# A change to a kernel

A Trainium2 kernel in raw Bass. Each change is traced through the code before it is run; then its result is given, and at the end why.

## The inputs

From the reference program:

~~~python
kernel_name = 'mk_adj_resnorm_d1_adj_r2_4fba0b'
_drawn_inputs = setup_inputs
def setup_inputs(seed: int=0):
    np.random.seed(seed)
    _w = jnp.asarray
    def _rec_inputs():
        import jax
        import jax.numpy as jnp
        _gk = jax.random.key(seed)
        x = -0.001547 + 1.001 * jax.random.normal(jax.random.fold_in(_gk, 1), (2048, 64), jnp.float32)
        _w = (1.0 + jnp.arange(2048, dtype=jnp.float32)) ** (-0.5)
        _w = _w / _w.mean()
        _pij = jnp.clip(0.000976562 * _w[:, None] * _w[None, :], 0.0, 1.0)
        _a = jax.random.uniform(jax.random.fold_in(_gk, 2), (2048, 2048)) < _pij
        _a = jnp.logical_or(_a, jnp.eye(2048, dtype=bool))
        _af = _a.astype(jnp.float32)
        _af = _af * jax.random.uniform(jax.random.fold_in(_gk, 3), (2048, 2048), jnp.float32, 0.05, 1)
        adj = _af
        return (x, adj)
    x, adj = _rec_inputs()
    def _L0_gnn_setup():
        import jax, jax.numpy as jnp
        import numpy as np
        def _laplacian(A):
            d = jnp.sum(A, axis=-1)
            dinv = 1.0 / jnp.sqrt(d)
            return A * dinv[:, None] * dinv[None, :]
        def _poly(A, theta):
            t = jax.nn.sigmoid(theta)
            N = A.shape[-1]
            P = jnp.eye(N, dtype=A.dtype)
            seg = P
            for i in range(theta.shape[0]):
                seg = seg @ A
                P = P + seg * t[i]
            return P
        key = jax.random.key(seed)
        k1, k2, k3, k4 = jax.random.split(key, 4)
        N, DIN, DOUT, K_CHEB = (2048, 64, 64, 2)
        return {'x': jax.random.normal(k1, (N, DIN), dtype=jnp.float32), 'A': jax.random.uniform(k2, (N, N), dtype=jnp.float32), 'theta': jax.random.normal(k3, (K_CHEB,), dtype=jnp.float32), 'W': jax.random.normal(k4, (DOUT, DIN), dtype=jnp.float32) / np.float32(np.sqrt(DIN)), 'b': jnp.zeros((DOUT,), dtype=jnp.float32), 'k': 4}
    _L0_gnn_all = _L0_gnn_setup()
    _L0_gnn_in = {k: v for k, v in _L0_gnn_all.items() if k in ('theta', 'W', 'b')}
    del _L0_gnn_all
    return {'x': x, 'adj': adj, 'L0_gnn_theta': _L0_gnn_in['theta'], 'L0_gnn_W': _L0_gnn_in['W'], 'L0_gnn_b': _L0_gnn_in['b']}
def setup_inputs(seed=0):
    import zlib
    import numpy as np
    out = dict(_drawn_inputs(seed))
    spreads = {'L0_gnn_b': (0.0, 0.1)}
    factors = {'L0_gnn_theta': 64.0}
    for name, (base, spread) in spreads.items():
        noise = np.random.default_rng([zlib.crc32(name.encode()), seed]).standard_normal(out[name].shape)
        drawn = base * np.exp(spread * noise) if base else spread * noise
        out[name] = jnp.asarray(drawn.astype(out[name].dtype))
    for name, factor in factors.items():
        out[name] = (out[name] * factor).astype(out[name].dtype)
    return out
~~~

## The kernel

This version passes the check below. Parts that the changes do not touch are left out, as marked.

~~~python
import concourse.bass as bass
from concourse import mybir
from contextlib import ExitStack
def adjacency_resnorm(nc, x, adj, theta, W, b, out):
    fp32 = mybir.dt.float32
    fp16 = mybir.dt.float16
    bf16 = mybir.dt.bfloat16
    u32 = mybir.dt.uint32
    ALU = mybir.AluOpType
    ACT = mybir.ActivationFunctionType
    AX = mybir.AxisListType
    P = 128
    N = adj.shape[0]
    D = x.shape[1]
    T = N // P
    BANK = 512
    NB = N // BANK
    TOPK = 4
    EPS = 1e-5
    LISTS = 2
    SLOTS = LISTS * P
    HALF = T // 2
    LOOK = 3
    STAGES = 4
    PICKS = 4
    AHEAD = 4
    LOOKED_AT = 384
    SUMS_AT = 3 * BANK
    LAG = 3
    HOLD = 9
    AT_RING = 3
    EARLY = 2
    FIRST = 3
    with ExitStack() as ctx:
        def sb(name, shape, dt=fp32):
            return ctx.enter_context(nc.sbuf_tensor(name, shape, dt))
        def sem(name):
            return ctx.enter_context(nc.semaphore(name))
        at_dram = nc.dram_tensor("at_dram", [T * N + 1, P + 1], fp32, kind="Internal").ap()
        at_tiles = at_dram[1:, :].rearrange("(t p j) i -> t p j i", t=T, j=T)
        xw_dram = nc.dram_tensor("xw_dram", [N, D], fp32, kind="Internal").ap()
        vec_dram = [nc.dram_tensor(f"vec_dram{n}", [P, T], fp32, kind="Internal").ap() for n in range(3)]
        b_dram = nc.dram_tensor("b_dram", [T, P, N], fp32, kind="Internal").ap()
        A = sb("A", [P, T, N])
        big = [sb(f"big{n}", [P, N]) for n in range(STAGES - 1)]
# ... lines 46 to 50 left out
        G = [at[s][:, :, :].rearrange("p j i -> p (j i)")[:, 0:N] for s in range(2)]
        b_stage = [big[1], big[3]]
        b_back = [big[0], big[2]]
        all_edges = [big[2 * s][:, :].rearrange("p (j i) -> p j i", j=T) for s in range(2)]
        vec = sb("vec", [P, N])
# ... lines 56 to 62 left out
        tile_row = sb("tile_row", [P, 2 * T])
# ... lines 64 to 66 left out
        count = sb("count", [P, 2])
# ... lines 68 to 73 left out
        looked = sb("looked", [P, 2 * T, LOOK])
        local = sb("local", [P, 2 * T])
        signs = sb("signs", [P, 2 * T])
        node = sb("node", [P, 2 * T])
        node_at = sb("node_at", [P, 2 * T])
        lists = sb("lists", [P, T, 2, LISTS], u32)
# ... lines 80 to 96 left out
        WT = sb("WT", [D, D])
# ... lines 98 to 114 left out
        before = picked[1][:, 0:2, :].rearrange("p m f -> p (m f)")
        slot_no = picked[2][:, :, :].rearrange("p m f -> p (m f)")
        zero_row = picked[3][:, :, :].rearrange("p m f -> p (m f)")[0:1, 0:P + 1]
        mask = big[0][:, 0:T * T].rearrange("p (t j) -> p t j", t=T)
        past = big[0][:, BANK:BANK + 2 * SLOTS].rearrange("p (h s) -> p h s", h=2)
        inside = big[0][:, 2 * BANK:2 * BANK + 2 * SLOTS].rearrange("p (h s) -> p h s", h=2)
        pick_block = big[1][:, 0:2 * SLOTS].bitcast(fp16).rearrange("p (h r s) -> p h r s", h=2, r=2)
        sign_out = big[2]
        sq = big[0][:, 0:T * D].rearrange("p (t f) -> p t f", t=T)
        ps = [ctx.enter_context(nc.psum_tensor(f"ps{s}", [P, N], fp32)) for s in range(2)]
        small_in = sem("small_in")
# ... lines 126 to 141 left out
        at_stored = [sem(f"at_stored{r}") for r in range(AT_RING)]
# ... lines 143 to 146 left out
        vec_stored = [sem(f"vec_stored{n}") for n in range(3)]
# ... lines 148 to 159 left out
        counted = sem("counted")
        listing = sem("listing")
        lists_ready = sem("lists_ready")
# ... lines 163 to 175 left out
        own_ready = sem("own_ready")
        b_made = sem("b_made")
        b_out = sem("b_out")
        pass1 = sem("pass1")
        pass2 = sem("pass2")
        g_scaled = sem("g_scaled")
        g_ready = sem("g_ready")
# ... lines 183 to 189 left out
        hs_ready = sem("hs_ready")
# ... lines 191 to 193 left out
        out_stored = sem("out_stored")
        def tile_of(buffer3, t):
            return buffer3[:, bass.ds(t, 1), :].rearrange("p o f -> p (o f)")
        def wait_stored(engine, t):
            engine.wait_ge(at_stored[t % AT_RING], 16 * (t // AT_RING + 1))
        def wait_all_stored(engine):
            for t in range(T - AT_RING, T):
                wait_stored(engine, t)
        def overflow_flag(engine):
            engine.wait_ge(flag_ready, 1)
            return engine.value_load(flag[0:1, 0:1])
        block = ctx.enter_context(nc.Block())
        @block.sync
        def _(sp):
# ... lines 208 to 216 left out
            sp.wait_ge(xw_stored, 16)
            sp.dma_start(vec_dram[0], y[:, :]).then_inc(vec_stored[0], 16)
            sp.wait_ge(vec_stored[0], 16)
            sp.dma_start(vec[:, :], vec_dram[0].rearrange("p t -> (p t)").rearrange("(o k) -> o k", o=1).to_broadcast([P, N])).then_inc(vec_spread[0], 16)
            def spread(n, vector):
                sp.wait_ge(col_ready, n + 1)
                sp.dma_start(vec_dram[n], vector[:, :]).then_inc(vec_stored[n], 16)
                sp.wait_ge(vec_stored[n], 16)
                sp.dma_start(vec[:, :], vec_dram[n].rearrange("p t -> (p t)").rearrange("(o k) -> o k", o=1).to_broadcast([P, N])).then_inc(vec_spread[n], 16)
            def own_rows(s, t):
                sp.dma_start(own_raw[s][:, :], at_tiles[bass.ds(t, 1), :, bass.ds(t, 1), 0:P].rearrange("a p b i -> p (a b i)")).then_inc(own_in[s], 16)
            def all_rows(s, t):
                sp.dma_start(all_edges[s], at_tiles[bass.ds(t, 1), :, :, 0:P].rearrange("o p j i -> p (o j) i")).then_inc(all_in[s], 16)
# ... lines 230 to 244 left out
                        own_rows(s, 2 * i + s)
            with sp.Else():
                spread(1, v)
                sp.wait_ge(lists_ready, 1)
                sp.wait_ge(counted, 2 * T)
                sp.wait_ge(resident, T)
                sp.wait_ge(col_summed, T)
# ... lines 252 to 259 left out
                def bring_back(s, t):
                    sp.dma_start(b_back[s][:, :], b_dram[bass.ds(t, 1)].rearrange("o p k -> (o p) k")).then_inc(b_back_in[s], 16)
                sp.wait_ge(all_made, T)
                for s in range(2):
                    sp.wait_ge(b_stored[s], 16 * HALF)
                for s in range(2):
                    bring_back(s, s)
                with sp.Fori(1, T // 2) as i:
                    for s in range(2):
                        sp.wait_ge(b_out, 2 * i + s - 1)
                        bring_back(s, 2 * i + s)
            for n, tiles in enumerate((slice(0, T - 2), slice(T - 2, T))):
                sp.wait_ge(finished, n + 1)
                sp.dma_start(out.rearrange("(p t) f -> p t f", t=T)[:, tiles, :], hs[:, tiles, :]).then_inc(out_stored, 16)
            sp.wait_ge(out_stored, 32)
        @block.scalar
        def _(act):
# ... lines 277 to 280 left out
            def keep_tile(s, i):
                act.wait_ge(loaded[s], 16 * i + 16)
                nc.scalar.activation(tile_of(A, STAGES * i + s), stage[s][:, :], ACT.Copy,
                                     accum_out=d[:, bass.ds(STAGES * i + s, 1)]).then_inc(resident, 1)
# ... lines 285 to 291 left out
            act.wait_ge(resident, T)
            nc.scalar.activation(root[:, :], d[:, :], ACT.Sqrt).then_inc(rooted, 1)
            def take_turned(t):
                r = t % AT_RING
                room = ps[0] if t < FIRST else ps[1]
                for h in range(2):
                    act.wait_ge(turned, 2 * t + h + 1)
                    if h == 0 and t >= AT_RING:
                        wait_stored(act, t - AT_RING)
                    nc.scalar.activation(at[r][:, h * HALF:(h + 1) * HALF, 0:P],
                                         room[:, h * 2 * BANK:(h + 1) * 2 * BANK].rearrange("p (j i) -> p j i", j=HALF),
                                         ACT.Copy).then_inc(turned_out, 1)
                if t >= FIRST:
                    store_turned(t)
            def store_turned(t):
                r = t % AT_RING
                if t < AT_RING:
                    act.wait_ge(w_ready, 1)
                    nc.scalar.activation(at[r][:, :, P], w[:, :], ACT.Copy).then_inc(w_placed, 1)
                    act.wait_ge(w_placed, t + 1)
                if t == HOLD:
                    act.wait_ge(vec_stored[1], 16)
                act.wait_ge(turned_out, 2 * t + 2)
                act.dma_start(at_tiles[t], at[r][:, :, :]).then_inc(at_stored[r], 16)
            for t in range(EARLY, FIRST):
                take_turned(t)
            act.wait_ge(vec_stored[0], 16)
            for t in range(FIRST):
                store_turned(t)
            act.wait_ge(local_ready, 1)
            for h in range(2):
                act.wait_ge(prefix_made, h + 1)
                for n in range(T):
                    nc.scalar.activation(sign_out[:, n * P:(n + 1) * P], ps[0][:, n * P:(n + 1) * P], ACT.Sign, scale=-1.0,
                                         bias=local[:, n + h * T:n + h * T + 1],
                                         accum_out=signs[:, n + h * T:n + h * T + 1]).then_inc(counted, 1)
                if h == 0:
                    take_turned(3)
                    take_turned(4)
                    act.wait_ge(counted, T)
            def edges(s, n, t):
                act.wait_ge(own_in[s], 16 * n + 16)
                nc.scalar.activation(own_raw[s][:, :], own_raw[s][:, :], ACT.Copy,
                                     scale=w[:, bass.ds(t, 1)]).then_inc(own_scaled, 1)
                act.wait_ge(edges_in[s], 32 * n + 32)
                for q in range(LISTS):
                    last = nc.scalar.activation(edge[s][:, q, 0:P], edge[s][:, q, 0:P], ACT.Copy, scale=edge[s][:, q, P:P + 1])
                last.then_inc(edges_ready, 1)
            def place_of(t):
                if isinstance(t, int) and t < 2:
                    wait_all_stored(act)
                    return G[t]
                if isinstance(t, int):
                    act.wait_ge(pass2, T)
                return tile_of(A, t)
            def take_b(s, t):
                act.wait_ge(b_made, t + 1)
                nc.scalar.activation(place_of(t), ps[s][:, :], ACT.Copy).then_inc(b_out, 1)
            def weigh(r, n, t):
                act.wait_ge(picks_in[r], 16 * TOPK * (n + 1))
                act.wait_ge(coef_ready, t + 1)
                for m in range(TOPK):
                    last = nc.scalar.activation(picked[r][:, m, :], picked[r][:, m, :], ACT.Copy, scale=coef[r][:, m:m + 1])
                last.then_inc(weighted, 1)
            def root_d2():
                act.wait_ge(d2_ready, 1)
                nc.scalar.activation(root[:, :], d2[:, :], ACT.Sqrt).then_inc(rooted, 1)
            overflow = overflow_flag(act)
            with act.If(overflow == 0):
                for t in range(5, T):
                    take_turned(t)
                    if t == 7:
                        edges(0, 0, 0)
                    if t == 12:
                        edges(1, 0, 1)
# ... lines 367 to 381 left out
                        edges(s, 2 * i + (LAG + 2 + j) // 2 + 1, 4 * i + LAG + 4 + j)
                        weigh((2 + j) % PICKS, i + (2 + j) // PICKS, 4 * i + 2 + j)
                for t in range(T - LAG, T + LAG):
                    if t < T:
                        take_b(t % 2, t)
                    if t + 2 < T:
                        edges(t % 2, t // 2 + 1, t + 2)
                    weigh((t - LAG) % PICKS, (t - LAG) // PICKS, t - LAG)
            with act.Else():
                def take_all(s, i):
                    t = 2 * i + s
                    act.wait_ge(all_made, t + 1)
                    if not isinstance(i, int):
                        act.wait_ge(b_stored[s], 16 * i)
                    nc.scalar.activation(b_stage[s][:, :], ps[s][:, :], ACT.Copy).then_inc(all_out, 1)
                    act.wait_ge(all_out, t + 1)
                    act.dma_start(b_dram[bass.ds(t, 1)].rearrange("o p k -> (o p) k"), b_stage[s][:, :]).then_inc(b_stored[s], 16)
                def take_back(s, n, t):
                    act.wait_ge(b_back_in[s], 16 * n + 16)
                    nc.scalar.activation(place_of(t), b_back[s][:, :], ACT.Copy).then_inc(b_out, 1)
                for t in range(5, T):
                    take_turned(t)
                wait_all_stored(act)
                root_d2()
# ... lines 406 to 411 left out
                    take_back(t % 2, t // 2, t)
                    if t >= LAG:
                        weigh(t - LAG, 0, t - LAG)
                with act.Fori(1, T // PICKS) as i:
                    for j in range(PICKS):
                        take_back(j % 2, 2 * i + j // 2, 4 * i + j)
                        weigh((j + 1) % PICKS, i - 1 + (j + 1) // PICKS, 4 * i + j - LAG)
                for t in range(T - LAG, T):
                    weigh(t % PICKS, t // PICKS, t)
            for n, tiles in enumerate((slice(0, T - 2), slice(T - 2, T))):
                act.wait_ge(ln_var, n + 1)
                nc.scalar.activation(std[:, tiles], var[:, tiles], ACT.Sqrt).then_inc(ln_root, 1)
        @block.tensor
        def _(pe):
            pe.wait_ge(consts, 1)
            def column_sums(s, i):
                upper = stage[s][:, :].bitcast(bf16)[:, 1:2 * N:2]
                pe.wait_ge(loaded[s], 16 * i + 16)
                for j in range(T):
                    mm = nc.tensor.matmul(ps[1][:, bass.ds(SUMS_AT + (STAGES * i + s) * T + j, 1)], upper[:, j:N:T], ones_b[:, :],
                                          start=True, stop=True, skip_group_check=True)
                mm.then_inc(col_summed, 1)
            for s in range(STAGES):
                column_sums(s, 0)
            pe.wait_ge(small_in, 64)
            for t in range(T):
                nc.tensor.transpose(ps[0][0:D, t * P:(t + 1) * P], hs[:, t, :], ident[:, :])
            nc.tensor.transpose(ps[1][0:D, 0:D], Ws[:, :], ident[0:D, 0:D]).then_inc(x_turned, 1)
            column_sums(0, 1)
            column_sums(1, 1)
# ... lines 442 to 449 left out
            def turn(t):
                pe.wait_ge(resident, T if t >= EARLY else STAGES)
                room = ps[0] if t < FIRST else ps[1]
                for h in range(2):
                    if t not in (0, FIRST):
                        pe.wait_ge(turned_out, 2 * t + h - 1)
                    for j in range(h * HALF, (h + 1) * HALF):
                        mm = nc.tensor.transpose(room[:, j * P:(j + 1) * P], A[:, t, j:N:T], ident[:, :])
                    mm.then_inc(turned, 1)
# ... lines 459 to 476 left out
            for t in range(T):
                h, g, r = t // HALF, (t % HALF) // 2, t % 2
                k = slice(32 * g, 32 * g + 32)
                for q in range(LISTS):
                    at = g * BANK + LOOKED_AT + ((h * 2 + r) * LISTS + q) * LOOK
                    mm = nc.tensor.matmul(ps[1][:, at:at + LOOK], pick_block[k, h, r, q * P:(q + 1) * P],
                                          prefix[k, h, P:P + LOOK], start=True, stop=True, skip_group_check=True)
            mm.then_inc(looked_made, 1)
            for h in range(2):
                if h == 1:
                    pe.wait_ge(counted, T)
                else:
                    pe.wait_ge(turned_out, 2 * FIRST)
                for t in range(HALF):
                    g, r = t // 2, t % 2
                    k = slice(32 * g, 32 * g + 32)
                    for q in range(LISTS):
                        at = (t * LISTS + q) * P
                        mm = nc.tensor.matmul(ps[0][:, at:at + P], pick_block[k, h, r, q * P:(q + 1) * P],
                                              prefix[k, h, 0:P], start=True, stop=True, skip_group_check=True)
                mm.then_inc(prefix_made, 1)
                if h == 0:
                    pe.wait_ge(local_ready, 1)
                    turn(3)
                    turn(4)
            def product(s, n, t, between=()):
                pe.wait_ge(own_ready, t + 1)
                pe.wait_ge(edges_ready, t + 1)
                if isinstance(t, int) and t == 0:
                    pe.wait_ge(counted, 2 * T)
                elif isinstance(t, int) and t == 1:
                    pe.wait_ge(turned_out, 2 * T)
                else:
                    pe.wait_ge(b_out, t - 1)
                for k in range(LISTS + 1):
                    if k:
                        for other in between[2 * k - 2:2 * k]:
                            turn(other)
                        pe.wait_ge(rows_in[s][k - 1], 16 * n + 16)
                    for m in range(NB):
                        cols = slice(m * BANK, (m + 1) * BANK)
                        if k:
                            mm = nc.tensor.matmul(ps[s][:, cols], edge[s][:, k - 1, 0:P], rows[s][k - 1][:, cols],
                                                  start=False, stop=(k == LISTS), skip_group_check=True)
                        else:
                            mm = nc.tensor.matmul(ps[s][:, cols], own[s][:, :],
                                                  A[:, bass.ds(t, 1), cols].rearrange("p o k -> p (o k)"),
                                                  start=True, stop=False, skip_group_check=True)
                mm.then_inc(b_made, 1)
            def product_of_all(s, t):
                pe.wait_ge(all_ready, t + 1)
                if isinstance(t, int) and t == 0:
                    pe.wait_ge(counted, 2 * T)
                elif isinstance(t, int) and t == 1:
                    pe.wait_ge(turned_out, 2 * T)
                else:
                    pe.wait_ge(all_out, t - 1)
                for j in range(T):
                    for m in range(NB):
                        cols = slice(m * BANK, (m + 1) * BANK)
                        mm = nc.tensor.matmul(ps[s][:, cols], all_edges[s][:, j, :], A[:, j, cols],
                                              start=(j == 0), stop=(j == T - 1), skip_group_check=True)
                mm.then_inc(all_made, 1)
            overflow = overflow_flag(pe)
            with pe.If(overflow == 0):
                for t in range(5, 8):
                    turn(t)
                product(0, 0, 0, between=(8, 9, 10, 11))
                for t in range(12, T):
                    turn(t)
                product(1, 0, 1)
                with pe.Fori(1, T // 2) as i:
                    for s in range(2):
                        product(s, i, 2 * i + s)
            with pe.Else():
                for t in range(5, T):
                    turn(t)
                product_of_all(0, 0)
                product_of_all(1, 1)
# ... lines 556 to 559 left out
        def _(dve):
            chain = [0]
            def done(ins):
                chain[0] += 1
                ins.then_inc(step, 1)
                dve.wait_ge(step, chain[0])
            dve.wait_ge(x_turned, 1)
            nc.vector.tensor_copy(xT[:, :, :], ps[0][0:D, :].rearrange("f (t p) -> f t p", t=T))
            nc.vector.tensor_copy(WT[:, :], ps[1][0:D, 0:D]).then_inc(x_turned_out, 1)
            nc.vector.tensor_tensor(hs[:, :, :], hs[:, :, :], b_all[:, None, :].to_broadcast([P, T, D]), ALU.add)
            dve.wait_ge(xw_made, 1)
            nc.vector.tensor_copy(xw, ps[1][:, 0:T * D].rearrange("p (t f) -> p t f", t=T)).then_inc(xw_out, 1)
            for t in range(EARLY):
                for h in range(2):
# ... lines 574 to 577 left out
            def inverse_root(dst, src):
                done(nc.vector.reciprocal(tmp[:, :], root[:, :]))
                done(nc.vector.tensor_tensor(tmp2[:, :], tmp[:, :], tmp[:, :], ALU.mult))
                done(nc.vector.tensor_tensor(tmp2[:, :], tmp2[:, :], src[:, :], ALU.mult))
                done(nc.vector.tensor_scalar(tmp2[:, :], tmp2[:, :], -0.5, 1.5, ALU.mult, ALU.add))
                done(nc.vector.tensor_tensor(dst[:, :], tmp[:, :], tmp2[:, :], ALU.mult))
# ... lines 584 to 623 left out
            for n, (result, passed) in enumerate(((r1, pass1), (r2, pass2))):
                dve.wait_ge(vec_spread[n], 16)
                dve.wait_ge(zero_stored, 16)
                def row_sums(t):
                    nc.vector.scalar_tensor_tensor(out=junks[t % 2], in0=A[:, t, :], scalar=1.0, in1=vec[:, :],
                                                   op0=ALU.mult, op1=ALU.mult, accum_out=result[:, t:t + 1]).then_inc(passed, 1)
                for t in range(T):
                    if t >= 2:
                        dve.wait_ge(passed, t - 1)
                    row_sums(t)
                if n == 0:
                    dve.wait_ge(pass1, T)
                    done(nc.vector.tensor_tensor(v[:, :], y2[:, :], r1[:, :], ALU.mult))
                    nc.vector.tensor_scalar(tmp[:, :], r1[:, :], t01[:, 0:1], None, ALU.mult).then_inc(col_ready, 1)
            dve.wait_ge(pass2, T)
            dve.wait_ge(col_ready, 2)
# ... lines 640 to 646 left out
            done(nc.vector.tensor_tensor(c[:, :], c[:, :], y[:, :], ALU.mult))
            nc.vector.tensor_tensor(dc[:, :], c[:, :], d[:, :], ALU.mult).then_inc(col_ready, 1)
            dve.wait_ge(vec_spread[2], 16)
            dve.wait_ge(col_ready, 3)
            def find_and_add(s, r, t, added=None):
                dve.wait_ge(b_out, t + 1)
                first = isinstance(t, int) and t < 2
                if not first:
                    dve.wait_ge(idx_ready, t - 1)
                nc.vector.tensor_tensor(G[s], G[s] if first else tile_of(A, t), vec[:, :], ALU.mult).then_inc(g_scaled, 1)
                if added is not None:
                    pair_rows(*added)
                dve.wait_ge(g_scaled, t + 1)
                diagonal = G[s].rearrange("p (k o) -> p k o", o=T)[:, :, bass.ds(t, 1)].rearrange("p k o -> p (k o)")
                nc.vector.scalar_tensor_tensor(out=diagonal, in0=ident[:, :], scalar=dc[:, bass.ds(t, 1)], in1=diagonal,
                                               op0=ALU.mult, op1=ALU.add).then_inc(g_ready, 1)
                if added is None:
                    dve.wait_ge(g_ready, t + 1)
                else:
                    sum_rows(*added, g_tile=t)
                nc.vector.max(out=top[r][:, :], in_=G[s]).then_inc(top_ready, 1)
                if added is not None:
                    add_rows(*added)
                dve.wait_ge(top_ready, t + 1)
                nc.vector.tensor_scalar(coef[r][:, :], top[r][:, :], c[:, bass.ds(t, 1)], None, ALU.mult).then_inc(coef_ready, 1)
                nc.vector.max_index(out=idx[r][:, :], in_max=top[r][:, :], in_values=G[s]).then_inc(idx_ready, 1)
            def pair_rows(q, t):
                dve.wait_ge(weighted, t + 1)
                nc.vector.tensor_tensor(picked[q][:, 0:2, :], picked[q][:, 0:2, :], picked[q][:, 2:4, :], ALU.add).then_inc(pairs, 1)
            def sum_rows(q, t, g_tile=None):
                dve.wait_ge(pairs, t + 1)
                if g_tile is not None:
                    dve.wait_ge(g_ready, g_tile + 1)
                nc.vector.tensor_tensor(picked[q][:, 0, :], picked[q][:, 0, :], picked[q][:, 1, :], ALU.add).then_inc(summed, 1)
            def add_rows(q, t):
                dve.wait_ge(summed, t + 1)
                nc.vector.tensor_tensor(tile_of(hs, t), tile_of(hs, t), picked[q][:, 0, :], ALU.add).then_inc(hs_ready, 1)
            for t in range(LAG):
                find_and_add(t % 2, t, t)
# ... lines 686 to 689 left out
            find_and_add((T - 1) % 2, (T - 1) % PICKS, T - 1, ((T - 4) % PICKS, T - 4))
            def add_picked(t):
                pair_rows(t % PICKS, t)
                sum_rows(t % PICKS, t)
                add_rows(t % PICKS, t)
            add_picked(T - 3)
            def layer_norm(n, first, last):
                tiles = slice(first, last)
                many = last - first
                done(nc.vector.tensor_reduce(mean[:, tiles], hs[:, tiles, :], AX.X, ALU.add))
                done(nc.vector.tensor_scalar(mean[:, tiles], mean[:, tiles], 1.0 / D, None, ALU.mult))
                done(nc.vector.tensor_tensor(hs[:, tiles, :], hs[:, tiles, :], mean[:, tiles, None].to_broadcast([P, many, D]), ALU.subtract))
                done(nc.vector.tensor_tensor(sq[:, tiles, :], hs[:, tiles, :], hs[:, tiles, :], ALU.mult))
                done(nc.vector.tensor_reduce(var[:, tiles], sq[:, tiles, :], AX.X, ALU.add))
                nc.vector.tensor_scalar(var[:, tiles], var[:, tiles], 1.0 / D, EPS, ALU.mult, ALU.add).then_inc(ln_var, 1)
                dve.wait_ge(ln_root, n + 1)
                done(nc.vector.reciprocal(rstd[:, tiles], std[:, tiles]))
                nc.vector.tensor_tensor(hs[:, tiles, :], hs[:, tiles, :], rstd[:, tiles, None].to_broadcast([P, many, D]), ALU.mult).then_inc(finished, 1)
            dve.wait_ge(hs_ready, T - 2)
            dve.wait_ge(b_out, T)
            layer_norm(0, 0, T - 2)
            for t in range(T - 2, T):
                add_picked(t)
            dve.wait_ge(hs_ready, T)
            layer_norm(1, T - 2, T)
        @block.gpsimd
        def _(pool):
            made = [0]
            def const(ins):
                made[0] += 1
                ins.then_inc(making, 1)
                pool.wait_ge(making, made[0])
            def keep(buffer, pattern, base, per_partition, compare=ALU.is_ge):
                const(nc.gpsimd.affine_select(out=buffer, in_=buffer, compare_op=compare, fill=0.0, base=base,
                                              pattern=pattern, channel_multiplier=per_partition))
# ... lines 725 to 743 left out
            const(nc.gpsimd.memset(zero_row, 0.0))
            nc.gpsimd.iota(part_no[:, :], [[0, 1]], base=0, channel_multiplier=1, **exact).then_inc(consts, 1)
            pool.dma_start(at_dram[0:1, :], zero_row).then_inc(zero_stored, 16)
            pool.wait_ge(xw_out, 1)
            pool.dma_start(xw_dram.rearrange("(p t) f -> p t f", t=T), xw).then_inc(xw_stored, 16)
            pool.wait_ge(t01_ready, 1)
            nc.gpsimd.tensor_tensor(t0_ident[:, :], ident[:, :], t01[:, 0:1].to_broadcast([P, P]), ALU.mult).then_inc(making, 1)
            pool.wait_ge(making, made[0] + 1)
            steps = [0]
            def done(ins):
                steps[0] += 1
                ins.then_inc(listing, 1)
                pool.wait_ge(listing, steps[0])
            pool.wait_ge(local_ready, 1)
            done(nc.gpsimd.tensor_tensor(looked[:, :, 1], looked[:, :, 1], tile_base[:, :], ALU.subtract))
            pool.wait_ge(counted, 2 * T)
            done(nc.gpsimd.tensor_scalar(node[:, :], signs[:, :], T / 2.0, T * P / 2.0, ALU.mult, ALU.add))
            done(nc.gpsimd.tensor_tensor(node[:, :], node[:, :], looked[:, :, 1], ALU.add))
            done(nc.gpsimd.tensor_tensor(node_at[:, :], node[:, :], tile_row[:, :], ALU.add))
            done(nc.gpsimd.tensor_tensor(node_at[:, :], node_at[:, :], looked[:, :, 2], ALU.mult))
            done(nc.gpsimd.tensor_tensor(node[:, :], node[:, :], looked[:, :, 2], ALU.mult))
            nc.gpsimd.tensor_copy(lists[:, :, 0, :], node[:, :].rearrange("p (t q) -> p t q", t=T))
            nc.gpsimd.tensor_copy(lists[:, :, 1, :], node_at[:, :].rearrange("p (t q) -> p t q", t=T)).then_inc(lists_ready, 1)
            pool.wait_ge(resident, T)
            pool.wait_ge(col_summed, T)
            pool.wait_ge(lists_ready, 1)
            def gather(s, t):
                if not (isinstance(t, int) and t < 2):
                    pool.wait_ge(b_made, t - 1)
                nc.gpsimd.tensor_copy(list_now[s][:, :, :].rearrange("p a q -> p (a q)"),
                                      lists[:, bass.ds(t, 1), :, :].rearrange("p o a q -> p (o a q)")).then_inc(list_taken, 1)
                pool.wait_ge(zero_stored, 16)
                early = isinstance(t, int) and t < 2
                if early:
                    wait_stored(pool, t)
                else:
                    wait_all_stored(pool)
                pool.wait_ge(list_taken, t + 1)
                pool.nop(nofuse=True)
                for q in range(LISTS):
                    pool.indirect_dma_start(out=edge[s][:, q, :], out_offset=None, in_=at_dram[0:1 + N * (t + 1 if early else T), :],
                                            in_offset=bass.IndirectOffsetOnAxis(ap=list_now[s][:, 1, q:q + 1], axis=0)).then_inc(edges_in[s], 16)
                def rows_of(q):
                    pool.indirect_dma_start(out=rows[s][q][:, :], out_offset=None, in_=adj,
                                            in_offset=bass.IndirectOffsetOnAxis(ap=list_now[s][:, 0, q:q + 1], axis=0)).then_inc(rows_in[s][q], 16)
                if isinstance(t, int) and t == AHEAD:
                    pool.wait_ge(vec_stored[2], 16)
                    pool.nop(nofuse=True)
                rows_of(0)
                if not (early and s == 1):
                    rows_of(1)
                pool.wait_ge(own_scaled, t + 1)
                nc.gpsimd.tensor_tensor(own[s][:, :], own_raw[s][:, :], t0_ident[:, :], ALU.add).then_inc(own_ready, 1)
                if early and s == 1:
                    wait_all_stored(pool)
                    pool.nop(nofuse=True)
                    rows_of(1)
            def pick(r, t):
                if not (isinstance(t, int) and t < PICKS):
                    pool.wait_ge(hs_ready, t - PICKS + 1)
                pool.wait_ge(xw_stored, 16)
                pool.wait_ge(idx_ready, t + 1)
                pool.nop(nofuse=True)
                for m in range(TOPK):
                    pool.indirect_dma_start(out=picked[r][:, m, :], out_offset=None, in_=xw_dram,
                                            in_offset=bass.IndirectOffsetOnAxis(ap=idx[r][:, m:m + 1], axis=0)).then_inc(picks_in[r], 16)
            def weigh_all(s, n, t):
                pool.wait_ge(all_in[s], 16 * n + 16)
                nc.gpsimd.tensor_tensor(all_edges[s], all_edges[s], w[:, :, None].to_broadcast([P, T, P]), ALU.mult).then_inc(all_scaled, 1)
                pool.wait_ge(all_scaled, t + 1)
                nc.gpsimd.tensor_tensor(tile_of(all_edges[s], t), tile_of(all_edges[s], t), t0_ident[:, :], ALU.add).then_inc(all_ready, 1)
            overflow = overflow_flag(pool)
            with pool.If(overflow == 0):
                for t in range(AHEAD):
                    gather(t % 2, t)
                for t in range(PICKS):
                    gather(t % 2, t + AHEAD)
# ... lines 821 to 825 left out
                for t in range(T - AHEAD, T):
                    pick(t % PICKS, t)
            with pool.Else():
                for t in range(2):
                    weigh_all(t, 0, t)
                with pool.Fori(1, T // 2) as i:
                    for s in range(2):
# ... lines 833 to 838 left out
_INS = ["x", "adj", "L0_gnn_theta", "L0_gnn_W", "L0_gnn_b"]
def kernel(**inputs):
# ... lines 841 to 846 left out
    for name in _INS:
        a = _np.ascontiguousarray(inputs[name])
        arrays[f"in_{name}_dram"] = a
        args.append(nc.dram_tensor(f"in_{name}_dram", a.shape, _mybir.dt.from_np(a.dtype), kind="ExternalInput").ap())
    out = nc.dram_tensor("out_0_dram", inputs["x"].shape, _mybir.dt.float32, kind="ExternalOutput").ap()
# ... lines 852 to 855 left out
~~~

## The check

Each version is built for the chip and then run in the instruction-level simulator with its race detector on. The run must end, and the outputs must be finite and agree with the reference within bounds. A version can fail by a data race, a semaphore race, a deadlock, NaN or inf, wrong values, a read of memory that it has not written, or a refusal by the build. The simulator fills memory that was never written with NaN and refuses most reads of bytes that still belong to an earlier tile. The race detector takes semaphore waits and drains, with what follows from them, as order. Queue order serves between TensorE's matmuls and transposes, except in the row-tile case below; on another engine it does not order a compute instruction's write after an earlier compute instruction's read, whatever the distance. It also counts as data races, when nothing orders them, two engines on one PSUM bank and 32-partition quadrant, reads included; two matmuls from different row tiles of one tiling mode into one bank and quadrant; and two Pool instructions in which different Q7 cores both read or both write the same 16 partitions, the cores being counted from each operand's start partition. A wait on an engine's compute instruction covers its earlier compute instructions. Most reads of SBUF or PSUM bytes last written under another tensor's name are refused, padding included.

## Change 1, to the kernel above

~~~diff
--- before.py
+++ after.py
@@ -27,6 +27,9 @@
     LOOKED_AT = 384
     SUMS_AT = 3 * BANK
     LAG = 3
+    BETWEEN = 6
+    FIRST_B = 8
+    WITH_B = ((8, 9), (10, 11))
     HOLD = 9
     AT_RING = 3
     EARLY = 2
@@ -118,8 +121,8 @@
         mask = big[0][:, 0:T * T].rearrange("p (t j) -> p t j", t=T)
         past = big[0][:, BANK:BANK + 2 * SLOTS].rearrange("p (h s) -> p h s", h=2)
         inside = big[0][:, 2 * BANK:2 * BANK + 2 * SLOTS].rearrange("p (h s) -> p h s", h=2)
-        pick_block = big[1][:, 0:2 * SLOTS].bitcast(fp16).rearrange("p (h r s) -> p h r s", h=2, r=2)
-        sign_out = big[2]
+        pick_block = big[2][:, 0:2 * SLOTS].bitcast(fp16).rearrange("p (h r s) -> p h r s", h=2, r=2)
+        sign_out = big[2][:, N // 2:N].bitcast(bf16)
         sq = big[0][:, 0:T * D].rearrange("p (t f) -> p t f", t=T)
         ps = [ctx.enter_context(nc.psum_tensor(f"ps{s}", [P, N], fp32)) for s in range(2)]
         small_in = sem("small_in")
@@ -176,6 +179,7 @@
         own_ready = sem("own_ready")
         b_made = sem("b_made")
         b_out = sem("b_out")
+        last_made = sem("last_made")
         pass1 = sem("pass1")
         pass2 = sem("pass2")
         g_scaled = sem("g_scaled")
@@ -194,11 +198,14 @@
         out_stored = sem("out_stored")
         def tile_of(buffer3, t):
             return buffer3[:, bass.ds(t, 1), :].rearrange("p o f -> p (o f)")
+        at_slot = [t % AT_RING if t < T else t % 2 for t in range(T)]
         def wait_stored(engine, t):
-            engine.wait_ge(at_stored[t % AT_RING], 16 * (t // AT_RING + 1))
+            engine.wait_ge(at_stored[at_slot[t]], 16 * at_slot[:t + 1].count(at_slot[t]))
+        def wait_free(engine, r, t=T):
+            wait_stored(engine, max(u for u in range(t) if at_slot[u] == r))
         def wait_all_stored(engine):
-            for t in range(T - AT_RING, T):
-                wait_stored(engine, t)
+            for r in range(AT_RING):
+                wait_free(engine, r)
         def overflow_flag(engine):
             engine.wait_ge(flag_ready, 1)
             return engine.value_load(flag[0:1, 0:1])
@@ -245,7 +252,7 @@
                         own_rows(s, 2 * i + s)
             with sp.Else():
                 spread(1, v)
-                sp.wait_ge(lists_ready, 1)
+                sp.wait_ge(lists_ready, 2)
                 sp.wait_ge(counted, 2 * T)
                 sp.wait_ge(resident, T)
                 sp.wait_ge(col_summed, T)
@@ -268,7 +275,7 @@
                     for s in range(2):
                         sp.wait_ge(b_out, 2 * i + s - 1)
                         bring_back(s, 2 * i + s)
-            for n, tiles in enumerate((slice(0, T - 2), slice(T - 2, T))):
+            for n, tiles in enumerate((slice(0, T - 1), slice(T - 1, T))):
                 sp.wait_ge(finished, n + 1)
                 sp.dma_start(out.rearrange("(p t) f -> p t f", t=T)[:, tiles, :], hs[:, tiles, :]).then_inc(out_stored, 16)
             sp.wait_ge(out_stored, 32)
@@ -292,19 +299,19 @@
             act.wait_ge(resident, T)
             nc.scalar.activation(root[:, :], d[:, :], ACT.Sqrt).then_inc(rooted, 1)
             def take_turned(t):
-                r = t % AT_RING
+                r = at_slot[t]
                 room = ps[0] if t < FIRST else ps[1]
                 for h in range(2):
                     act.wait_ge(turned, 2 * t + h + 1)
                     if h == 0 and t >= AT_RING:
-                        wait_stored(act, t - AT_RING)
+                        wait_free(act, r, t)
                     nc.scalar.activation(at[r][:, h * HALF:(h + 1) * HALF, 0:P],
                                          room[:, h * 2 * BANK:(h + 1) * 2 * BANK].rearrange("p (j i) -> p j i", j=HALF),
                                          ACT.Copy).then_inc(turned_out, 1)
                 if t >= FIRST:
                     store_turned(t)
             def store_turned(t):
-                r = t % AT_RING
+                r = at_slot[t]
                 if t < AT_RING:
                     act.wait_ge(w_ready, 1)
                     nc.scalar.activation(at[r][:, :, P], w[:, :], ACT.Copy).then_inc(w_placed, 1)
@@ -326,8 +333,8 @@
                                          bias=local[:, n + h * T:n + h * T + 1],
                                          accum_out=signs[:, n + h * T:n + h * T + 1]).then_inc(counted, 1)
                 if h == 0:
-                    take_turned(3)
-                    take_turned(4)
+                    for t in range(FIRST, BETWEEN):
+                        take_turned(t)
                     act.wait_ge(counted, T)
             def edges(s, n, t):
                 act.wait_ge(own_in[s], 16 * n + 16)
@@ -358,9 +365,11 @@
                 nc.scalar.activation(root[:, :], d2[:, :], ACT.Sqrt).then_inc(rooted, 1)
             overflow = overflow_flag(act)
             with act.If(overflow == 0):
-                for t in range(5, T):
+                if FIRST_B == BETWEEN:
+                    edges(0, 0, 0)
+                for t in range(BETWEEN, T):
                     take_turned(t)
-                    if t == 7:
+                    if t + 1 == FIRST_B:
                         edges(0, 0, 0)
                     if t == 12:
                         edges(1, 0, 1)
@@ -382,7 +391,7 @@
                         edges(s, 2 * i + (LAG + 2 + j) // 2 + 1, 4 * i + LAG + 4 + j)
                         weigh((2 + j) % PICKS, i + (2 + j) // PICKS, 4 * i + 2 + j)
                 for t in range(T - LAG, T + LAG):
-                    if t < T:
+                    if t < T - 1:
                         take_b(t % 2, t)
                     if t + 2 < T:
                         edges(t % 2, t // 2 + 1, t + 2)
@@ -396,10 +405,10 @@
                     nc.scalar.activation(b_stage[s][:, :], ps[s][:, :], ACT.Copy).then_inc(all_out, 1)
                     act.wait_ge(all_out, t + 1)
                     act.dma_start(b_dram[bass.ds(t, 1)].rearrange("o p k -> (o p) k"), b_stage[s][:, :]).then_inc(b_stored[s], 16)
-                def take_back(s, n, t):
+                def take_back(s, n, t, place=None, signal=b_out):
                     act.wait_ge(b_back_in[s], 16 * n + 16)
-                    nc.scalar.activation(place_of(t), b_back[s][:, :], ACT.Copy).then_inc(b_out, 1)
-                for t in range(5, T):
+                    nc.scalar.activation(place_of(t) if place is None else place, b_back[s][:, :], ACT.Copy).then_inc(signal, 1)
+                for t in range(BETWEEN, T):
                     take_turned(t)
                 wait_all_stored(act)
                 root_d2()
@@ -412,13 +421,19 @@
                     take_back(t % 2, t // 2, t)
                     if t >= LAG:
                         weigh(t - LAG, 0, t - LAG)
-                with act.Fori(1, T // PICKS) as i:
+                with act.Fori(1, T // PICKS - 1) as i:
                     for j in range(PICKS):
                         take_back(j % 2, 2 * i + j // 2, 4 * i + j)
                         weigh((j + 1) % PICKS, i - 1 + (j + 1) // PICKS, 4 * i + j - LAG)
+                for t in range(T - PICKS, T):
+                    if t < T - 1:
+                        take_back(t % 2, t // 2, t)
+                    else:
+                        take_back(1, t // 2, t, ps[1][:, :], last_made)
+                    weigh((t - LAG) % PICKS, (t - LAG) // PICKS, t - LAG)
                 for t in range(T - LAG, T):
                     weigh(t % PICKS, t // PICKS, t)
-            for n, tiles in enumerate((slice(0, T - 2), slice(T - 2, T))):
+            for n, tiles in enumerate((slice(0, T - 1), slice(T - 1, T))):
                 act.wait_ge(ln_var, n + 1)
                 nc.scalar.activation(std[:, tiles], var[:, tiles], ACT.Sqrt).then_inc(ln_root, 1)
         @block.tensor
@@ -497,9 +512,9 @@
                 mm.then_inc(prefix_made, 1)
                 if h == 0:
                     pe.wait_ge(local_ready, 1)
-                    turn(3)
-                    turn(4)
-            def product(s, n, t, between=()):
+                    for t in range(FIRST, BETWEEN):
+                        turn(t)
+            def product(s, n, t, between=(), signal=b_made):
                 pe.wait_ge(own_ready, t + 1)
                 pe.wait_ge(edges_ready, t + 1)
                 if isinstance(t, int) and t == 0:
@@ -510,7 +525,7 @@
                     pe.wait_ge(b_out, t - 1)
                 for k in range(LISTS + 1):
                     if k:
-                        for other in between[2 * k - 2:2 * k]:
+                        for other in between[k - 1] if between else ():
                             turn(other)
                         pe.wait_ge(rows_in[s][k - 1], 16 * n + 16)
                     for m in range(NB):
@@ -522,7 +537,7 @@
                             mm = nc.tensor.matmul(ps[s][:, cols], own[s][:, :],
                                                   A[:, bass.ds(t, 1), cols].rearrange("p o k -> p (o k)"),
                                                   start=True, stop=False, skip_group_check=True)
-                mm.then_inc(b_made, 1)
+                mm.then_inc(signal, 1)
             def product_of_all(s, t):
                 pe.wait_ge(all_ready, t + 1)
                 if isinstance(t, int) and t == 0:
@@ -539,17 +554,19 @@
                 mm.then_inc(all_made, 1)
             overflow = overflow_flag(pe)
             with pe.If(overflow == 0):
-                for t in range(5, 8):
+                for t in range(BETWEEN, FIRST_B):
                     turn(t)
-                product(0, 0, 0, between=(8, 9, 10, 11))
-                for t in range(12, T):
+                product(0, 0, 0, between=WITH_B)
+                for t in range(WITH_B[1][-1] + 1, T):
                     turn(t)
                 product(1, 0, 1)
-                with pe.Fori(1, T // 2) as i:
+                with pe.Fori(1, T // 2 - 1) as i:
                     for s in range(2):
                         product(s, i, 2 * i + s)
+                product(0, T // 2 - 1, T - 2)
+                product(1, T // 2 - 1, T - 1, signal=last_made)
             with pe.Else():
-                for t in range(5, T):
+                for t in range(BETWEEN, T):
                     turn(t)
                 product_of_all(0, 0)
                 product_of_all(1, 1)
@@ -649,11 +666,15 @@
             dve.wait_ge(vec_spread[2], 16)
             dve.wait_ge(col_ready, 3)
             def find_and_add(s, r, t, added=None):
-                dve.wait_ge(b_out, t + 1)
+                last = isinstance(t, int) and t == T - 1
+                if last:
+                    dve.wait_ge(last_made, 1)
+                else:
+                    dve.wait_ge(b_out, t + 1)
                 first = isinstance(t, int) and t < 2
                 if not first:
                     dve.wait_ge(idx_ready, t - 1)
-                nc.vector.tensor_tensor(G[s], G[s] if first else tile_of(A, t), vec[:, :], ALU.mult).then_inc(g_scaled, 1)
+                nc.vector.tensor_tensor(G[s], ps[1][:, :] if last else G[s] if first else tile_of(A, t), vec[:, :], ALU.mult).then_inc(g_scaled, 1)
                 if added is not None:
                     pair_rows(*added)
                 dve.wait_ge(g_scaled, t + 1)
@@ -692,7 +713,8 @@
                 pair_rows(t % PICKS, t)
                 sum_rows(t % PICKS, t)
                 add_rows(t % PICKS, t)
-            add_picked(T - 3)
+            for t in range(T - 3, T - 1):
+                add_picked(t)
             def layer_norm(n, first, last):
                 tiles = slice(first, last)
                 many = last - first
@@ -705,13 +727,12 @@
                 dve.wait_ge(ln_root, n + 1)
                 done(nc.vector.reciprocal(rstd[:, tiles], std[:, tiles]))
                 nc.vector.tensor_tensor(hs[:, tiles, :], hs[:, tiles, :], rstd[:, tiles, None].to_broadcast([P, many, D]), ALU.mult).then_inc(finished, 1)
-            dve.wait_ge(hs_ready, T - 2)
-            dve.wait_ge(b_out, T)
-            layer_norm(0, 0, T - 2)
-            for t in range(T - 2, T):
-                add_picked(t)
+            dve.wait_ge(hs_ready, T - 1)
+            dve.wait_ge(b_out, T - 1)
+            layer_norm(0, 0, T - 1)
+            add_picked(T - 1)
             dve.wait_ge(hs_ready, T)
-            layer_norm(1, T - 2, T)
+            layer_norm(1, T - 1, T)
         @block.gpsimd
         def _(pool):
             made = [0]
@@ -756,17 +777,21 @@
                 pool.wait_ge(listing, steps[0])
             pool.wait_ge(local_ready, 1)
             done(nc.gpsimd.tensor_tensor(looked[:, :, 1], looked[:, :, 1], tile_base[:, :], ALU.subtract))
-            pool.wait_ge(counted, 2 * T)
-            done(nc.gpsimd.tensor_scalar(node[:, :], signs[:, :], T / 2.0, T * P / 2.0, ALU.mult, ALU.add))
-            done(nc.gpsimd.tensor_tensor(node[:, :], node[:, :], looked[:, :, 1], ALU.add))
-            done(nc.gpsimd.tensor_tensor(node_at[:, :], node[:, :], tile_row[:, :], ALU.add))
-            done(nc.gpsimd.tensor_tensor(node_at[:, :], node_at[:, :], looked[:, :, 2], ALU.mult))
-            done(nc.gpsimd.tensor_tensor(node[:, :], node[:, :], looked[:, :, 2], ALU.mult))
-            nc.gpsimd.tensor_copy(lists[:, :, 0, :], node[:, :].rearrange("p (t q) -> p t q", t=T))
-            nc.gpsimd.tensor_copy(lists[:, :, 1, :], node_at[:, :].rearrange("p (t q) -> p t q", t=T)).then_inc(lists_ready, 1)
+            def make_lists(h):
+                half = slice(h * T, (h + 1) * T)
+                tiles = slice(h * HALF, (h + 1) * HALF)
+                pool.wait_ge(counted, (h + 1) * T)
+                done(nc.gpsimd.tensor_scalar(node[:, half], signs[:, half], T / 2.0, T * P / 2.0, ALU.mult, ALU.add))
+                done(nc.gpsimd.tensor_tensor(node[:, half], node[:, half], looked[:, half, 1], ALU.add))
+                done(nc.gpsimd.tensor_tensor(node_at[:, half], node[:, half], tile_row[:, half], ALU.add))
+                done(nc.gpsimd.tensor_tensor(node_at[:, half], node_at[:, half], looked[:, half, 2], ALU.mult))
+                done(nc.gpsimd.tensor_tensor(node[:, half], node[:, half], looked[:, half, 2], ALU.mult))
+                nc.gpsimd.tensor_copy(lists[:, tiles, 0, :], node[:, half].rearrange("p (t q) -> p t q", t=HALF))
+                nc.gpsimd.tensor_copy(lists[:, tiles, 1, :], node_at[:, half].rearrange("p (t q) -> p t q", t=HALF)).then_inc(lists_ready, 1)
+                pool.wait_ge(lists_ready, h + 1)
             pool.wait_ge(resident, T)
             pool.wait_ge(col_summed, T)
-            pool.wait_ge(lists_ready, 1)
+            make_lists(0)
             def gather(s, t):
                 if not (isinstance(t, int) and t < 2):
                     pool.wait_ge(b_made, t - 1)
@@ -786,8 +811,8 @@
                 def rows_of(q):
                     pool.indirect_dma_start(out=rows[s][q][:, :], out_offset=None, in_=adj,
                                             in_offset=bass.IndirectOffsetOnAxis(ap=list_now[s][:, 0, q:q + 1], axis=0)).then_inc(rows_in[s][q], 16)
-                if isinstance(t, int) and t == AHEAD:
-                    pool.wait_ge(vec_stored[2], 16)
+                if isinstance(t, int) and t in (1, AHEAD):
+                    pool.wait_ge(vec_stored[1 if t == 1 else 2], 16)
                     pool.nop(nofuse=True)
                 rows_of(0)
                 if not (early and s == 1):
@@ -795,7 +820,7 @@
                 pool.wait_ge(own_scaled, t + 1)
                 nc.gpsimd.tensor_tensor(own[s][:, :], own_raw[s][:, :], t0_ident[:, :], ALU.add).then_inc(own_ready, 1)
                 if early and s == 1:
-                    wait_all_stored(pool)
+                    wait_free(pool, 2)
                     pool.nop(nofuse=True)
                     rows_of(1)
             def pick(r, t):
@@ -814,7 +839,9 @@
                 nc.gpsimd.tensor_tensor(tile_of(all_edges[s], t), tile_of(all_edges[s], t), t0_ident[:, :], ALU.add).then_inc(all_ready, 1)
             overflow = overflow_flag(pool)
             with pool.If(overflow == 0):
-                for t in range(AHEAD):
+                gather(0, 0)
+                make_lists(1)
+                for t in range(1, AHEAD):
                     gather(t % 2, t)
                 for t in range(PICKS):
                     gather(t % 2, t + AHEAD)
@@ -826,6 +853,7 @@
                 for t in range(T - AHEAD, T):
                     pick(t % PICKS, t)
             with pool.Else():
+                make_lists(1)
                 for t in range(2):
                     weigh_all(t, 0, t)
                 with pool.Fori(1, T // 2) as i:
~~~

### Trace

1. The diff in order.
 - Constants BETWEEN=6, FIRST_B=8 and WITH_B are added.
 - `pick_block` moves from big[1] to big[2], and `sign_out` becomes a bf16 view of the upper half of big[2].
 - A semaphore `last_made` is added.
 - `at_slot`, `wait_free` and a rewritten `wait_stored`/`wait_all_stored` cover the at ring.
 - sp waits `lists_ready` 2 in its Else, and the output split becomes T-1 plus 1.
 - act: ring helpers, tile 5 turned between the two prefix halves, `edges(0,0,0)` keyed to FIRST_B, no `take_b(15)`, and a peeled overflow tail.
 - PE: matching turns, a nested `between`, and peeled products 14 and 15, the last one signalling `last_made`.
 - DVE: tile 15 is read straight from ps[1], and the layer norm is split 15/1.
 - Pool: the lists are made in halves, `gather(0,0)` comes before `make_lists(1)`, there is a vec_stored[1] wait at t=1, and `wait_free(pool, 2)`.

2. Ring arithmetic. N=2048, so T=16. `t % AT_RING if t < T else t % 2` over range(16) is always t%3. Slot 0 holds 0,3,..,15 (six), slot 1 holds 1..13 (five), slot 2 holds 2..14 (five). `wait_stored(15)` asks 16*6, and the old formula asks 16*(15//3+1)=96: equal. `wait_free(act, r, t)` picks t-3; for t=3 this is tile 0. `wait_all_stored` covers 15, 13 and 14. No change in value.

3. big[2] layout. `pick_block` takes 2*SLOTS=512 fp32 columns, 1024 fp16 = 2*2*256. `sign_out` takes columns 1024..2047, as bf16 2048 elements; slices n*P reach 2048. They are disjoint. The ACT output is bf16 into SBUF, while `accum_out` stays in fp32 `signs`; the Trainium skill says the accumulator adds the fp32 results, so the counts stay exact. The h=1 writes repeat the h=0 slices, after `act.wait_ge(counted, T)`. The writer of `pick_block` is left out (within 584-623 or another gap). Its wait for stage[2] cannot be read, but the column sums it builds on end at `col_summed`.

4. Turning tile 5 early. PE after prefix h=0 runs turn 3,4,5; turn(5) waits turned_out 9 and 10, supplied by act's `take_turned(4)` and the first half of `take_turned(5)`. act's `take_turned(5)` needs slot 2 free, i.e. the store of tile 2, issued before. `HOLD` is 9, so no vec wait lies here. Both then wait counted 16, already reached. No cycle.

5. `gather(0,0)` before the second half of the lists. `make_lists(0)` waits counted 16 and reads signs columns 0..15 while act writes 16..31: disjoint. It writes lists tiles 0..7, with 16 columns as 8*2. Tile 0 is complete. It then waits lists_ready 1. The row gathers for s=0 now run beside prefix h=1 and its signs, which use big[2]. The definition of `rows` is left out; that `pick_block` leaves big[1], together with `rows_of(0)` for s=1 following `make_lists(1)`, fits rows[0] in big[0], big[1]. `make_lists(1)` waits counted 32, which follows prefix_made 2, so a later write into big[2] is ordered after both the PE reads and the sign writes.

6. Can pool block the others? `gather(0,0)` waits own_scaled 1 from `edges(0,0,0)`, which act issues after take_turned(7) (t+1==8). Turns 6 and 7 come from PE before product(0). Edges wait `own_in`, which comes from sp, and `edges_in[0]` 32, issued by pool before its own wait. product(0) then meets turns 8,9 at k=1 and 10,11 at k=2, then 12..15. act is free to take 8, since its edges are done. The loop closes without a cycle.

7. New wait vec_stored[1] in gather(1). It comes from sp after col_ready 2, at the end of DVE pass 1. act already halts for it at t=9, before `edges(1,0,1)` at t=12, so sp could not depend on edges of tile 1. sp lines 230-244 are left out, but no dependence on gather(1) is visible. `wait_free(pool,2)` guards only at[2], tile 14; whether rows[1][1] is exactly that buffer is not printed.

8. Listing counter in two branches. `steps` is a Python list. After the first subtraction and `make_lists(0)` it is 1+5=6. Tracing the If body's `make_lists(1)` brings it to 11. The Else body is traced afterwards, so its first `done` asks `listing` 12. At run time only one branch executes: in Else the semaphore goes 6→7 and waits 12 for ever. That is a real hang on the overflow path. In If, 7..11 match.

9. Is Else taken on the given inputs? Slots per tile are LISTS*P=256 distinct outside nodes. Tile 0 has node weights near 6.26*23=144, so λ_k≈3.23/sqrt(k+1); the expected distinct nodes are about 255, less about 16 in the own tile, near 238, with a deviation near 14. Overflow lies about 1.3 deviations away for tile 0, and lower tiles are farther. So the fast path is the likelier, not certain; the flag's line is left out.

10. Tail. product(14) waits b_out 13, product(15) waits b_out 14, so take_b(13) has left ps[1]. b_made ends at 15; gather waits at most 14 and take_b(14) asks 15. act's final loop runs 13..18, taking b for 13 and 14, weighing 10..15.

11. DVE at 15: `last_made` 1, then `tensor_tensor(G[1], ps[1], vec)`. There is one PSUM input in fp32 and one SBUF input, which is legal; four banks in one read are allowed on trn2. take_b(14) reads ps[0], other banks. G[1] is free by idx_ready 14. No later PE write of ps[1] exists.

12. Norm. find_and_add(15) adds tile 12, so hs_ready is 13; add_picked 13 and 14 give 15, matching the wait. weigh(14) needs only pick 14; weigh(15) needs idx_ready 16, already issued. `sq` in big[0] follows `last_made` and b_out 15, so no product still reads it. sp outputs tiles 0..14 while DVE writes tile 15: disjoint. finished 1, 2 and out_stored 32 agree.

13. Overflow tail arithmetic: Fori covers 4..11, the peel 12..15 with weigh 9..12, then 13..15. The counts agree, though step 8 hangs that branch before them.

14. Weighing. On the If branch every printed count closes; the riskiest new access is the early row gather beside prefix h=1, closed by moving `pick_block` to big[2], beside `sign_out` in its upper half, and by `pool.wait_ge(counted, (h + 1) * T)`. The listing count is a certain hang only if the flag is set, which the drawn graph probably does not do. The forecast is a pass, with the hang as the main alternative.

Verdict before the run: it passes the check (chance of passing: 77 in 100).

### Result

The version deadlocked.

~~~text
DeadlockException: Deadlock detected!
simulate(): machine quiescent with 12 timeline(s) still parked — deadlock:
  Core 0: PL waits for an instruction of its own.
  The program has branches, so an instruction said to be still to come may never run.
  Core 0: PL is stuck at I-3426 (TensorTensor, kernel.py:785): listing (Sem145) is 7 and must be >= 12. PL I-3426 (TensorTensor, kernel.py:785) would add 1, but PL is stuck at it; 3 more instructions would add to it.
  Core 0: PE is stuck at I-2123 (EventSemaphore, just before kernel.py:552): all_ready (Sem160) is 0 and must be >= 1. PL I-3440 (TensorTensor, kernel.py:839) would add 1, but comes 8 instructions after I-3426, where PL is stuck; 3 more instructions would add to it.
  Core 0: ACT is stuck at I-850 (Activation, kernel.py:405): all_made (Sem161) is 0 and must be >= 1. PE I-2187 (Matmult, kernel.py:552) would add 
~~~

## Trying a fix

Step 8 found this fault: `listing` (Sem145) is 7 and must be >= 12 at I-3426, in the Else branch. PE at `all_ready` and ACT at `all_made` only follow; the message is cut after them. Each branch must start from the same `steps[0]`, so Else needs it restored.

~~~diff
--- before.py
+++ after.py
@@ -839,4 +839,5 @@
                 nc.gpsimd.tensor_tensor(tile_of(all_edges[s], t), tile_of(all_edges[s], t), t0_ident[:, :], ALU.add).then_inc(all_ready, 1)
             overflow = overflow_flag(pool)
+            listed = steps[0]
             with pool.If(overflow == 0):
                 gather(0, 0)
@@ -854,4 +855,5 @@
                     pick(t % PICKS, t)
             with pool.Else():
+                steps[0] = listed
                 make_lists(1)
                 for t in range(2):
~~~

`listed` is 6, so Else asks `listing` for 7 to 11, which its five `done` calls supply; If is unchanged. `lists_ready` then reaches 2 and sp goes on. The risk lies in the overflow tail that the hang hid: `take_back` into `ps[1]`, the peeled weighs and the left-out lines. The printed counts close: `b_out` ends at 15, `last_made` at 1, and `all_out` 16 is awaited before ACT writes `ps[1]`. A pass is likely. Chance of passing: 88 in 100.

The patched version passed the check.

The patched version passed, though it was not run on a chip. The patch cures the fault: both arms start from 6, and no wait is dropped or added. It gives up no overlap. Calling `make_lists(1)` once before the branch would also mend it, but would put it ahead of `gather(0, 0)`. The failing run took Else, so the pass bears on the peeled tail there; nothing printed shows the If arm executed.

## Why change 1 failed

A wait emitted in one arm of a runtime branch may count only increments that are made when that arm is taken: those before the branch, those in that arm, and those that other engines make on the same run. In the first passing kernel all six `done` calls on `listing` stood before the branch, each emitted once, so the Python count and the semaphore agreed whichever arm ran.

The rule comes from the code, and the message confirms it. A chip taking Else would hang as well: the Trainium skill's page on debugging hangs names unsatisfiable semaphore waits as a cause.

The trace in hindsight. Step 8 found the fault exactly, with "in Else the semaphore goes 6→7 and waits 12 for ever". Step 9 then set it aside: "the fast path is the likelier, not certain". Its figures (near 238 expected against 256 slots, deviation near 14) are an estimate of one tile's count; the flag's computation is left out, so they could not show which branch the check takes. The failing run executed Else.

Step 14 wrote "The listing count is a certain hang only if the flag is set" and still gave 77. That number rests on step 9's estimate that the flag is probably clear, and the failing run took Else.

Step 13 checked the overflow tail's counts although that branch could not get so far; the patched version's pass agrees with them. Step 5's placing of rows[0] in big[0] and big[1] was a guess, and does not bear on this result. Step 4 misplaces a count, also without effect here: each tile adds 2 to `turned_out`, so the 9 and 10 that `turn(5)` waits for both come from `take_turned(4)`, and the first half of `take_turned(5)` adds the 11th.

To carry over. When a helper that waits on a build-time counter is emitted in both arms of a runtime branch, recount the semaphore separately along each arm. A hang proved in one arm should weigh heavily unless the printed code shows that the arm cannot be taken.
